# A change to a kernel

A Trainium2 kernel in raw Bass. Each change is traced through the code before it is run; then its result is given, and at the end why.

## The inputs

From the reference program:

~~~python
kernel_name = 'mk_vit_tower_cls_d2_tok_img1024_r4_85823e'
~~~

The reference program's inputs, by name, type and shape:

~~~text
x: float32 [8, 256, 64, 2]
cls_tok: float32 [1, 1, 256]
L0_tok_log_dt: float32 [256]
L0_tok_inv_A_real: float32 [256, 64]
L0_tok_A_imag: float32 [256, 64]
L0_tok_B_ri: float32 [256, 64, 2]
L0_attn_W_qkv: float32 [256, 768]
L0_attn_b_qkv: float32 [768]
L0_attn_W_proj: float32 [256, 256]
L0_attn_b_proj: float32 [256]
L0_ffn_Wr: float32 [256, 8]
L0_ffn_W1: float32 [8, 256, 384]
L0_ffn_W2: float32 [8, 384, 256]
L0_ffn_W3: float32 [8, 256, 384]
L1_attn_in_proj_w: float32 [768, 256]
L1_attn_in_proj_b: float32 [768]
L1_attn_out_proj_w: float32 [256, 256]
L1_attn_out_proj_b: float32 [256]
L1_attn_Qp_w: float32 [64, 256]
L1_attn_Qp_b: float32 [64]
L1_attn_Kp_w: float32 [64, 256]
L1_attn_Kp_b: float32 [64]
L1_attn_Vp_w: float32 [256, 256]
L1_attn_Vp_b: float32 [256]
L1_attn_lam: float32 []
L1_attn_ff1_w: float32 [1024, 256]
L1_attn_ff1_b: float32 [1024]
L1_attn_ff2_w: float32 [256, 1024]
L1_attn_ff2_b: float32 [256]
L1_attn_ln1_g: float32 [256]
L1_attn_ln1_b: float32 [256]
L1_attn_ln2_g: float32 [256]
L1_attn_ln2_b: float32 [256]
L1_ffn_w_gate: float32 [704, 256]
L1_ffn_w_up: float32 [704, 256]
L1_ffn_w_down: float32 [256, 704]
~~~

## The kernel

This version passes the check below. Parts that the changes do not touch are left out, as marked.

~~~python
import math
from contextlib import ExitStack
import concourse.bass as bass
from concourse import mybir
ALU = mybir.AluOpType
ACT = mybir.ActivationFunctionType
AX = mybir.AxisListType
F32 = mybir.dt.float32
I32 = mybir.dt.int32
U32 = mybir.dt.uint32
ds = bass.ds
P = 128
BATCH = 8
HID = 256
SEQ = 256
# ... lines 16 to 18 left out
TILES = BATCH * 2 + 1
# ... lines 20 to 24 left out
        self.base, self.before, self.n = 0, 0, 0
    def begin(self):
        self.before, self.n = self.base + self.n, 0
# ... lines 28 to 37 left out
    def wait(self):
        self.eng.wait_ge(self.sem, self.base + self.n)
# ... lines 40 to 58 left out
def accurate_exp(nc, s, x, n, p):
    ts, stt = nc.vector.tensor_scalar, nc.vector.scalar_tensor_tensor
# ... lines 61 to 66 left out
    s(stt(x, p, -LN2_HIGH, x, ALU.mult, ALU.add))
    s.wait()
    s(stt(x, p, -LN2_LOW, x, ALU.mult, ALU.add))
# ... lines 70 to 73 left out
    for k in range(6, 0, -1):
        s(stt(p, p, 1.0 / math.factorial(k), x, ALU.add, ALU.mult))
        s.wait()
    s(stt(x, p, 1.0, n, ALU.add, ALU.mult))
    s.wait()
def tokenizer(nc, mem, io, loads, sem, sb, pb):
# ... lines 80 to 103 left out
    ps = pb("tk_ps", [P, 8, 512])
# ... lines 105 to 122 left out
    with nc.Block() as block:
# ... lines 124 to 260 left out
        def _(dve):
            s = Steps(dve, vst)
            tt, ts, stt = nc.vector.tensor_tensor, nc.vector.tensor_scalar, nc.vector.scalar_tensor_tensor
# ... lines 264 to 266 left out
            s(stt(zr, decay, -0.5, dt, ALU.mult, ALU.mult))
            s(stt(zi, frequency[:, :], 0.5, dt, ALU.mult, ALU.mult))
# ... lines 269 to 284 left out
            s(stt(Q[:, 1, :, 1], zi, 2.0, rden, ALU.mult, ALU.mult))
            s.wait()
            dve.sem_inc(chain, 1)
            def grow(m, j, lo, n, parts):
                hs = slice(lo, lo + n)
# ... lines 290 to 310 left out
            s(stt(W16[:, 1], Q[:, 0, :, 8], 2.0, W[:, 1], ALU.mult, ALU.mult))
# ... lines 312 to 359 left out
        def _(pe):
            def products(k, p, first):
# ... lines 362 to 369 left out
                for i in range(HB // 2):
                    for r in range(2):
                        for j in range(2):
                            for q in range(2):
                                rows = slice(q * NST, (q + 1) * NST)
                                outs = slice((2 * j + q) * NB, (2 * j + q + 1) * NB)
# ... lines 376 to 387 left out
            for g in range(BATCH):
                for a in range(NA):
                    for j in range(2):
                        half = slice(j * HH, (j + 1) * HH)
# ... lines 392 to 394 left out
def aggregate(nc, mem, tiles=range(TILES)):
    for t in tiles:
        nc.vector.bn_aggr(mem["mv"][:, t, :], mem["bn"][:, t, :])
def reciprocal_deviation(nc, pool, mem, s, ranges=(slice(0, TILES),)):
    mv, rstd, mhalf = mem["mv"], mem["rstd"], mem["mhalf"]
    for r in ranges:
        s(nc.gpsimd.tensor_scalar(rstd[:, r], mv[:, r, 1], LN_EPS, None, ALU.add))
        s(nc.gpsimd.memset(mhalf[:, r], -0.5))
    s.wait()
    for r in ranges:
        s(nc.gpsimd.tensor_tensor(rstd[:, r], rstd[:, r], mhalf[:, r], ALU.pow))
    s.wait()
def shift(nc, pool, mem, s, ranges=(slice(0, TILES),)):
    for r in ranges:
        s(nc.gpsimd.tensor_tensor(mem["nmr"][:, r], mem["mv"][:, r, 0], mem["rstd"][:, r], ALU.mult))
    s.wait()
    for r in ranges:
        s(nc.gpsimd.tensor_scalar(mem["nmr"][:, r], mem["nmr"][:, r], -1.0, None, ALU.mult))
    s.wait()
# ... lines 414 to 420 left out
def normalise(nc, mem, t, out):
    h, mv, rstd = mem["h"], mem["mv"], mem["rstd"]
    if isinstance(t, int):
        src, m, r = h[:, t, :], mv[:, t, 0:1], rstd[:, t:t + 1]
    else:
        src, m, r = h[:, ds(t, 1), :], mv[:, ds(t, 1), 0], rstd[:, ds(t, 1)]
# ... lines 427 to 436 left out
def banded_scores(nc, s, S, T):
    tt, stt = nc.vector.tensor_tensor, nc.vector.scalar_tensor_tensor
    s(stt(T[0], T[0], 0.1, T[1], ALU.add, ALU.add))
# ... lines 440 to 445 left out
def banded_attention(nc, mem, w, d, loads, sem, sb, pb):
# ... lines 447 to 457 left out
    S = sb("ba_s", [P, 2, 2, TOK])
# ... lines 459 to 468 left out
    ROWS = 32
    ptm = sb("ba_ptm", [P, 2, BATCH, ROWS])
# ... lines 471 to 473 left out
    ps = pb("ba_ps", [P, 8, 512])
    XB, QB, KB, VB, CB, YB = 0, 1, 3, 5, 6, 7
    names = ("xn_ready", "x_ps", "xt_ready", "xc_ready", "q_ps", "k_ps", "qk_sb", "v_ps", "v_sb", "s_ps",
# ... lines 477 to 481 left out
    FIRST, REST = (slice(0, 2), slice(CLS, TILES)), (slice(2, CLS),)
    with nc.Block() as block:
# ... lines 484 to 494 left out
        def _(pool):
# ... lines 496 to 498 left out
            reciprocal_deviation(nc, pool, mem, s, FIRST)
# ... lines 500 to 510 left out
            for u in range(2):
                front(u, u)
                with_bias(u, u)
                if u == 0:
                    pool.wait_ge(z["stat_rest"], 1)
                    reciprocal_deviation(nc, pool, mem, s, REST)
# ... lines 517 to 528 left out
            reciprocal_deviation(nc, pool, mem, s, (slice(0, CLS),))
        @block.scalar
        def _(act):
# ... lines 532 to 586 left out
            nc.scalar.activation(ptm[:, :, :, :].rearrange("p c b m -> p c (b m)")[:, :, 0:(ROWS + 1) * (BATCH - 1) + 1:ROWS + 1],
# ... lines 588 to 595 left out
        def _(dve):
            s = Steps(dve, z["vst"], 16)
            tt, ts, stt = nc.vector.tensor_tensor, nc.vector.tensor_scalar, nc.vector.scalar_tensor_tensor
            def measure(tiles, done):
                for t in tiles:
                    s(nc.vector.bn_stats(mem["bn"][:, t, :], h[:, t, :]))
                s.wait()
                for t in tiles:
                    s(nc.vector.bn_aggr(mem["mv"][:, t, :], mem["bn"][:, t, :]))
# ... lines 605 to 614 left out
            def values(u):
                dve.wait_ge(z["v_ps"], u + 1)
                tt(v[:, ds(u, 1), :, :] if not isinstance(u, int) else v[:, u],
                   ps[:, VB, :].rearrange("p (c d) -> p c d", c=2), bc(w["bv"][:, :], 1, 2), ALU.add
                   ).then_inc(z["v_sb"], 1)
            def output(u, p):
# ... lines 621 to 624 left out
                for t in range(2):
                    s(stt(on[:, t, :], vc[:, ds(u, 1), :], E[:, p, t, 0:1], ps[:, VB, t * SEQ:(t + 1) * SEQ],
# ... lines 627 to 632 left out
            def add(u, p):
# ... lines 634 to 639 left out
                for t in range(2):
                    s(nc.vector.bn_stats(mem["bn"][:, ds(2 * u + t, 1), :], h[:, ds(2 * u + t, 1), :]))
                s.wait()
            BAND, FINISH = 8, 8
            def body(u, p, first, more):
# ... lines 645 to 654 left out
                if more:
                    values(u + 1)
# ... lines 657 to 661 left out
            nc.vector.tensor_reduce(sel[:, :], ident[:, :].rearrange("p (g m) -> p m g", m=ROWS)[:, 0:BATCH, :], AX.X, ALU.add
# ... lines 663 to 668 left out
            values(0)
# ... lines 670 to 691 left out
            aggregate(nc, mem, range(CLS - 1))
            nc.vector.bn_aggr(mem["mv"][:, CLS - 1, :], mem["bn"][:, CLS - 1, :]).then_inc(z["mv_ready"], 1)
# ... lines 694 to 696 left out
            s(nc.vector.bn_stats(mem["bn"][:, CLS, :], h[:, CLS, :]))
            s.wait()
            aggregate(nc, mem, (CLS,))
        @block.tensor
        def _(pe):
# ... lines 702 to 725 left out
            def values(u, p):
                for t in range(2):
                    for k in range(KC):
                        last = nc.tensor.matmul(ps[:, VB, t * SEQ:(t + 1) * SEQ], xT[:, p, k, 1 + t * P:1 + (t + 1) * P],
                                                w["qkv"][:, k, 2 * SEQ:3 * SEQ],
                                                start=(k == 0), stop=(k == KC - 1))
                last.then_inc(z["v_ps"], 1)
# ... lines 733 to 800 left out
            def body(u, p, first, more):
# ... lines 802 to 814 left out
                values(u + 1, 1 - p)
# ... lines 816 to 823 left out
            values(0, 0)
# ... lines 825 to 833 left out
            for b in range(BATCH):
                for c in range(2):
                    g = ROWS * ((2 * b + c) % 4)
                    last = nc.tensor.matmul(ps[g:g + ROWS, VB, 0:SEQ], ptm[:, c, b, :], v[:, b, c, :],
# ... lines 838 to 868 left out
def routed_experts(nc, mem, w, d, loads, sem, sb, pb):
# ... lines 870 to 882 left out
    before = sb("ex_before", [P, P])
# ... lines 884 to 922 left out
    ps = pb("ex_ps", [P, 8, 512])
# ... lines 924 to 928 left out
    names = ("norm_ready", "pst", "vst", "fetched", "xn_ready", "x_ps", "xs_ready", "lg_ps", "const_ready", "d_ready",
# ... lines 930 to 936 left out
    with nc.Block() as block:
# ... lines 938 to 965 left out
        def _(pool):
# ... lines 967 to 983 left out
            reciprocal_deviation(nc, pool, mem, s, (slice(CLS, TILES),))
            pool.sem_inc(z["norm_ready"], 1)
# ... lines 986 to 1029 left out
        def _(dve):
            tt, ts, stt = nc.vector.tensor_tensor, nc.vector.tensor_scalar, nc.vector.scalar_tensor_tensor
# ... lines 1032 to 1034 left out
            def rows_normalised(u):
                if u == BATCH:
                    dve.wait_ge(z["norm_ready"], 1)
# ... lines 1038 to 1095 left out
            FIRST, REST = slice(0, FULL), slice(FULL, NT)
# ... lines 1097 to 1136 left out
            def other_rows():
                s(nc.vector.tensor_reduce(begin[:, REST], behind[:, REST, :], AX.X, ALU.add))
                s.wait()
                s(stt(begin[:, REST], nth[:, 0:NT - FULL], off[:, 1, 0:1], begin[:, REST], ALU.add, ALU.add))
# ... lines 1141 to 1148 left out
            def packing():
                s(stt(delta[:, :], cum[:, 0:NE], float(P), base[:, :], ALU.mult, ALU.subtract))
                s(stt(jump[:, :], ahead[:, :], -float(FULL), cum[:, 0:NE], ALU.add, ALU.add))
                s(stt(limit[:, :], used[:, :], float(P), base[:, :], ALU.mult, ALU.add))
# ... lines 1153 to 1336 left out
def fused_attention(nc, mem, w, d, loads, sem, sb, pb):
    ident, zt, h = mem["ident"], mem["z"], mem["h"]
    pos_i, share, y_rows = mem["pos_i"], mem["share"], d["y_rows"]
    NH, DH, R, KEEP, FILL = 16, 16, 64, 51, 5
# ... lines 1341 to 1344 left out
    LONG = 16 * TOK
# ... lines 1346 to 1348 left out
    ROWS = 4 * DH
# ... lines 1350 to 1360 left out
    ks = sb("fa_ks", [P, 2, LONG + 1], F32R)
# ... lines 1362 to 1400 left out
    sg = sb("fa_sg", [P, 2])
    sbo = sb("fa_sbo", [P, SEQ])
    dm = sb("fa_dm", [P, KC, NH])
    got = sb("fa_got", [P, 2, 2, SEQ])
    late = got[0:BATCH].rearrange("p t a n -> p (t a n)")
    E2c, WKc, s2c = late[:, 0:W5], late[:, W5:2 * W5], late[:, 2 * W5:2 * W5 + TOK]
    at = sb("fa_at", [P, 2, 2], U32)
    bs, av, dev = sb("fa_bs", [P, 2, 6]), sb("fa_av", [P, 2, 2]), sb("fa_dev", [P, 2, 2])
    v2all = qs[:, 0, 0:BATCH * 2 * SEQ].bitcast(F32).rearrange(
        "p (b c n) -> p b c n", b=BATCH, c=2)
    ps = pb("fa_ps", [P, 8, 512])
    SB, ST, CB, FB = 0, 4, 6, 7
    names = ("norm_ready", "pst", "vst", "vtop", "vfin", "ast", "sig_ready", "w_ready", "wo_ready", "sbo_ps", "sbo_ready", "const_ready",
             "xnc_ready", "xct_ps", "xct_sb", "vc_ps", "vc_ready", "vc_out", "vc_in", "v2c_in", "xn_ready", "zb_ready", "x_ps", "x_taken",
             "q_ps", "q_taken", "k_ps", "k_taken", "qh_ready", "kh_ready", "ql_ready", "kl_ready", "blk_ready", "vblk_ready",
             "q_out", "k_out", "q_in", "k_in", "q2_ps", "q2_taken", "v_ps", "va_taken", "v2_taken", "v2_out", "cq_ps", "mc_ready",
             "pc_ready", "s2row_ready", "s2row_out", "s_ps", "max_done", "nmh_ready", "nms_ready", "mt_ps", "mt_taken", "m_in", "pt_ps",
             "pt_taken", "s2_ps", "m2_ready", "e2_ready", "wk_done", "wk_ready", "wt_ps", "wt_taken", "wc_ps", "wc_taken", "ck_ps",
# ... lines 1419 to 1425 stand in the diff
    TURNED_AT = {0: (0,), 1: (1,), 2: (2, 3), 3: (4,), 4: (5,), 5: (6,), 6: (7, 8), 7: (9,), 8: (10,), 9: (11,), 10: (12,),
                 11: (13,), 12: (14,), 13: (15,)}
    HEADS_AT = {10: (0, 1), 11: (2, 3), 12: (4, 5), 13: (6, 7), 14: (8, 9), 15: (10, 11), 16: (12, 13), 17: (14, 15)}
    MAXES_AT = {11: (0, 1), 12: (2, 3), 13: (4, 5), 14: (6, 7), 15: (8, 9), 16: (10, 11), 17: (12, 13, 14, 15)}
    def bank(j):
        return SB + 2 * (j % 2)
    def staged(eng, body):
        for u in range(BATCH):
            body(u, u % 2, u == 0, u + 1 < BATCH, u + 2 < BATCH, u + 3 < BATCH)
    def slots(strips):
        return strips[:, :, 0:LONG].rearrange("r p (h n) -> r p h n", h=NH)
    def head(j, lo, n):
        return slice(j * TOK + lo, j * TOK + lo + n)
    def group(g):
        return slice(8 * g, 8 * g + 8)
    with nc.Block() as block:
        @block.sync
        def _(sp):
# ... lines 1444 to 1464 left out
            def strips_in(u, p, part, out, read):
# ... lines 1466 to 1475 left out
                else:
                    for i in range(4):
                        sp.dma_start(ks[DH * i:DH * (i + 1), p, 0:LONG].bitcast(F32), src[i // 2]).then_inc(z[read], 16)
            def first_strips_in(part, half):
                cols = slice(half * LONG // 2, (half + 1) * LONG // 2)
                src = d["fa_qk"][part, 0][:, :, NH // 2 * half:NH // 2 * (half + 1), :].rearrange("a d h n -> a d (h n)")
                done = z["half_in"] if half == 0 else z[("q_in", "k_in")[part]]
# ... lines 1483 to 1486 left out
                else:
                    for i in range(4):
                        sp.dma_start(ks[DH * i:DH * (i + 1), 0, cols].bitcast(F32), src[i // 2]).then_inc(done, 16)
# ... lines 1490 to 1498 left out
            def values_out(u, p):
                sp.wait_ge(z["v2_taken"], 2 * u + 2)
# ... lines 1501 to 1524 left out
            def all_class_scores():
                sp.wait_ge(z["s2row_out"], 16 * BATCH)
                sp.wait_ge(z["mixed"], BATCH + 1)
# ... lines 1528 to 1569 left out
            sp.wait_ge(z["vc_out"], 16)
            class_values(0, 0)
            sparse_class_values(0, 0)
            class_scores(0)
            max_rows(0, 0, 0)
            values_out(0, 0)
            for u in range(BATCH):
                body(u, u % 2, u + 1 < BATCH)
            sp.wait_ge(z["fetched"], 16 * len(loads))
        @block.gpsimd
        def _(pool):
            s = Steps(pool, z["pst"])
            g = nc.gpsimd
            def step(ins):
                s(ins)
                s.wait()
# ... lines 1586 to 1600 stand in the diff
                if not isinstance(u, int) or u:
                    pool.wait_ge(z["xn_ready"], u)
                pool.sem_inc(z["pool_go"], 1)
                ps_(g.tensor_scalar(dev[:, 0], av[:, :, 1], LN_EPS, None, ALU.add))
                ps_.wait()
                ps_(g.tensor_tensor(dev[:, 0], dev[:, 0], mem["mhalf"][:, 0:2], ALU.pow))
                ps_.wait()
                ps_(g.tensor_tensor(dev[:, 1], av[:, :, 0], dev[:, 0], ALU.mult))
                ps_.wait()
                pool.sem_inc(z["pool_go"], 1)
# ... lines 1611 to 1619 stand in the diff
            step(g.memset(dm[:, :, :], 1.0))
            step(g.affine_select(out=dm[:, :, :], in_=dm[:, :, :], compare_op=ALU.is_ge, fill=0.0, base=0,
                                 pattern=[[128, KC], [-16, NH]], channel_multiplier=1))
            step(g.affine_select(out=dm[:, :, :], in_=dm[:, :, :], compare_op=ALU.is_ge, fill=0.0, base=15,
                                 pattern=[[-128, KC], [16, NH]], channel_multiplier=-1))
            pool.wait_ge(z["mixed"], 1)
            step(g.memset(mem["mhalf"][:, 0:2], -0.5))
            reciprocal_deviation(nc, pool, mem, s, (slice(CLS, TILES),))
            shift(nc, pool, mem, s, (slice(CLS, TILES),))
            pool.sem_inc(z["normc_ready"], 1)
            deviations(0)
            routed_rows(1)
            def base(u):
                pool.wait_ge(z["xn_ready"], u + 1)
                g.tensor_tensor(zt[:, ds(2 * u, 2), :], xn[:, :, :], bc(sbo[:, :], 1, 2), ALU.add
                                ).then_inc(z["zb_ready"], 1)
# ... lines 1636 to 1671 left out
            def body(u, p, first, more, two, three):
# ... lines 1673 to 1684 left out
                if three:
                    routed_rows(u + 3)
# ... lines 1687 to 1692 left out
            step(g.tensor_scalar(w["o"][:, :, :], w["o"][:, :, :], sg[:, 0:1], None, ALU.mult))
            pool.sem_inc(z["wo_ready"], 1)
            clear_spent(pool, mem)
            pool.wait_ge(z["sbo_ready"], 1)
            base(0)
            pool.wait_ge(z["xnc_ready"], 1)
            step(g.memset(zt[:, CLS, :], 0.0))
            step(g.tensor_tensor(zt[0:BATCH, CLS, :], xnc[0:BATCH, :], sbo[0:BATCH, :], ALU.add))
            step(g.memset(vblk[:, :, :, :], 0.0))
            step(g.tensor_copy(vblk[0:NH, 0, :, DH], ident[0:NH, 0:NH]))
            step(g.tensor_copy(vblk[0:NH, 1, :, DH], ident[0:NH, 0:NH]))
            deviations(1)
            low_maxima(0, 0)
            routed_rows(2)
            low_maxima(0, 1)
# ... lines 1708 to 1713 stand in the diff
            cp(sg[:, 1:2], w["lam"][:, :], ACT.Exp, scale=-1.0).then_inc(z["ast"], 1)
            act.wait_ge(z["const_ready"], 1)
            for p in range(2):
                cp(qs[ROWS:P, p, :], v2c[ROWS:P, 0, 0:1].broadcast_to([P - ROWS, LONG]), ACT.Copy
                   ).then_inc(z["qrows_ready"], 1)
            act.wait_ge(z["normc_ready"], 1)
            normalised(nc, mem, h, CLS, xnc[:, :]).then_inc(z["xnc_ready"], 1)
            def rows(u):
                if not isinstance(u, int) or u:
                    act.wait_ge(z["zb_ready"], u)
                    act.wait_ge(z["x_ps"], u)
                act.wait_ge(z["norm_ready"], u + 1)
                for t in range(2):
                    last = cp(xn[:, t, :], h[:, ds(2 * u + t, 1), :].rearrange("p o n -> p (o n)"), ACT.Identity, bias=dev[:, 1, t:t + 1],
                              scale=dev[:, 0, t:t + 1])
# ... lines 1729 to 1741 left out
                       ).then_inc(z["q_taken"], 1)
            def keys(u):
                if not isinstance(u, int) or u:
                    act.wait_ge(z["kl_ready"], u)
                    act.wait_ge(z["blk_ready"], 2 * u)
                for c in range(KC):
                    act.wait_ge(z["k_ps"], KC * u + c + 1)
                    cp(kf[:, c, :], ps[:, SB + 2 + c, 0:TOK], ACT.Identity, bias=w["bqk"][:, KC + c:KC + c + 1]
                       ).then_inc(z["k_taken"], 1)
            def sparse_operands(u):
                act.wait_ge(z["q2_ps"], 2 * u + 1)
                cp(q2[0:R, :], ps[0:R, SB, 0:TOK], ACT.Identity, bias=w["bq2"][:, 0:1], scale=0.125
                   ).then_inc(z["q2_taken"], 1)
                act.wait_ge(z["q2_ps"], 2 * u + 2)
                cp(k2[0:R, :], ps[0:R, SB + 1, 0:TOK], ACT.Identity, bias=w["bq2"][:, 1:2]).then_inc(z["q2_taken"], 1)
# ... lines 1757 to 1763 stand in the diff
                act.wait_ge(z["mc_ready"], u + 1)
                if not isinstance(u, int) or u:
                    act.wait_ge(z["pt_ps"], u)
                cp(pc[:, :], ps[0:NH, SB, 0:TOK], ACT.Exp, bias=nmc[:, 0:1]).then_inc(z["pc_ready"], 1)
                if not isinstance(u, int) or u:
                    act.wait_ge(z["s2row_out"], 16 * u)
                cp(s2row[:, :], ps[0:1, SB + 1, 0:TOK], ACT.Copy).then_inc(z["s2row_ready"], 1)
                act.wait_ge(z["pc_ready"], u + 1)
                if not isinstance(u, int) or u >= 2:
                    act.wait_ge(z["quad_ps"], QUADS * (u - 1))
                cp(e0T[0:NH, p, SEQ:TOK], pc[:, 0:1], ACT.Copy).then_inc(z["e0_ready"], 1)
            def turned_class_probs(u, p):
                act.wait_ge(z["pt_ps"], u + 1)
                cp(pcT[:, p, :, :], ps[:, FB, 0:2 * NH].rearrange("p (c h) -> p c h", c=2), ACT.Copy
                   ).then_inc(z["pt_taken"], 1)
# ... lines 1779 to 1786 left out
            def probs(u, j):
# ... lines 1788 to 1790 left out
                cp(eT[:, j % 8, :], ps[:, ST + j % 2, :], ACT.Exp).then_inc(z["e_ready"], 1)
# ... lines 1792 to 1797 left out
            def sparse_probs(u):
# ... lines 1799 to 1801 left out
                for t in range(2):
                    last = cp(E2[:, t, 0:TOK], ps[:, ST + t, 0:TOK], ACT.Exp, bias=nm2[:, t:t + 1],
# ... lines 1804 to 1817 left out
            def body(u, p, first, more, two, three):
# ... lines 1819 to 1840 left out
                if more:
                    values(u + 1, 1 - p, 0)
# ... lines 1843 to 1847 left out
                if more:
                    values(u + 1, 1 - p, 1)
# ... lines 1850 to 1875 left out
            values(0, 0, 0)
            values(0, 0, 1)
# ... lines 1878 to 1886 left out
        def _(dve):
            tt, ts, stt = nc.vector.tensor_tensor, nc.vector.tensor_scalar, nc.vector.scalar_tensor_tensor
# ... lines 1889 to 1900 left out
            s(ts(sg[:, 0:1], sg[:, 1:2], 1.0, None, ALU.add))
            s.wait()
            s(nc.vector.reciprocal(sg[:, 0:1], sg[:, 0:1]))
            s.wait()
            s(ts(sg[:, 1:2], sg[:, 0:1], -1.0, 1.0, ALU.mult, ALU.add))
            s.wait()
            dve.sem_inc(z["sig_ready"], 1)
            def mix_class():
                rows = slice(0, BATCH)
                dve.wait_ge(z["got_c"], 32)
                for a in range(2):
                    s(stt(h[rows, CLS, :], xn[rows, a, :], share[rows, a, CLS:TILES], h[rows, CLS, :], ALU.mult, ALU.add))
                    s.wait()
                s(nc.vector.bn_stats(mem["bn"][:, CLS, :], h[:, CLS, :]))
                s.wait()
                nc.vector.bn_aggr(mem["mv"][:, CLS, :], mem["bn"][:, CLS, :]).then_inc(z["mixed"], 1)
            def mix(u, part):
                if part == 0:
                    mx.unit(u)
                    dve.wait_ge(z["got_in"], 64 * (u + 1))
                elif part == 2:
                    if not isinstance(u, int) or u:
                        dve.wait_ge(z["norm_ready"], u)
# ... lines 1924 to 1927 left out
                    return
                mx.wait()
                if part == 3:
                    dve.sem_inc(z["dve_go"], 1)
                    for t in range(2):
                        last = nc.vector.bn_aggr(av[:, t, :], bs[:, t, :])
                    last.then_inc(z["mixed"], 1)
                    mx.end()
                    return
                for t in range(2):
                    tile = ds(2 * u + t, 1)
                    mx(stt(h[:, tile, :], got[:, t, part, :].unsqueeze(1), share[:, part, tile], h[:, tile, :], ALU.mult,
                           ALU.add))
            def mix_all(u):
                for part in range(4):
# ... lines 1943 to 1951 stand in the diff
            s.wait()
            dve.sem_inc(z["const_ready"], 1)
            TOP_STEPS = 2 * (2 * ROUNDS + 1) + 2 * 5
            st = Steps(dve, z["vtop"], TOP_STEPS)
            def high_queries(u, p):
                if not isinstance(u, int) or u:
                    dve.wait_ge(z["q_out"], 64 * u)
                dve.wait_ge(z["q_taken"], KC * (u + 1))
                high_part(nc.vector, qhl[:, 0], qf[:, p]).then_inc(z["qh_ready"], 1)
            def high_keys(u):
                if not isinstance(u, int) or u:
                    dve.wait_ge(z["k_out"], 64 * u)
                dve.wait_ge(z["k_taken"], KC * (u + 1))
                high_part(nc.vector, khl[:, 0], kf[:, :, :]).then_inc(z["kh_ready"], 1)
            def values(u, p, t):
# ... lines 1967 to 1973 stand in the diff
                    dve.wait_ge(z["pc_ready"], u)
                dve.wait_ge(z["cq_ps"], u + 1)
                nc.vector.tensor_reduce(nmc[:, :], ps[0:NH, SB, 0:TOK], AX.X, ALU.max, negate=True
                                        ).then_inc(z["mc_ready"], 1)
            def head_max(u, j):
                if j == 0 and (not isinstance(u, int) or u):
                    dve.wait_ge(z["ck_ps"], u)
                    dve.wait_ge(z["nms_ready"], 2 * u)
                dve.wait_ge(z["s_ps"], N * u + j + 1)
                b = bank(j)
                nc.vector.tensor_reduce(nm[:, :, j], ps[:, b:b + 2, 0:TOK], AX.X, ALU.max, negate=True
                                        ).then_inc(z["max_done"], 1)
            def high_maxima(u, k):
                if not isinstance(u, int) or u:
                    dve.wait_ge(z["mt_ps"], 2 * u + k - 1)
                dve.wait_ge(z["max_done"], N * u + 8 * k + 8)
                high_part(nc.vector, nms[:, :, k, 0], nm[:, :, group(k)]).then_inc(z["nmh_ready"], 1)
            def sparse_max(u):
# ... lines 1992 to 1994 left out
                nc.vector.tensor_reduce(nm2[:, :], ps[:, ST:ST + 2, 0:TOK], AX.X, ALU.max, negate=True
# ... lines 1996 to 2008 left out
            def kept_weights(s, src, dst, total, keptv, rv, om):
                s(stt(dst, dst, -1.5, src, ALU.is_lt, ALU.mult))
# ... lines 2011 to 2013 left out
                s(stt(keptv, total, 1e-9, keptv, ALU.mult, ALU.add))
# ... lines 2015 to 2025 left out
            def keep_weights(u, t):
                kept_weights(st, E2[:, t, 0:TOK], WK[:, t, 0:TOK], sums2[:, t:t + 1], kept[:, t:t + 1], r2[:, t:t + 1],
                             sg[:, 1:2])
# ... lines 2029 to 2039 left out
            def statistics(u):
                dve.wait_ge(z["z_added"], u + 1)
                for t in range(2):
                    nc.vector.bn_stats(mem["bn"][:, ds(2 * u + t, 1), :], zt[:, ds(2 * u + t, 1), :]
# ... lines 2044 to 2050 left out
            def class_row_weights():
                dve.wait_ge(z["e2c_ready"], 1)
                B8 = slice(0, BATCH)
                for r in range(ROUNDS):
                    keep_round(s, r, E2c[:, :], WKc[:, :], top[B8, :], rep[B8, :])
                kept_weights(s, E2c[:, 0:TOK], WKc[:, 0:TOK], sums2c[:, 0:1], kept[B8, 0:1], r2c[:, 0:1], sg[B8, 1:2])
# ... lines 2057 to 2065 left out
            def body(u, p, first, more, two, three):
                st.unit(u)
                rounds = iter([(t, r) for t in range(2) for r in range(ROUNDS)])
                for sl in range(SLOTS):
# ... lines 2070 to 2072 left out
                        high_queries(u + 1, 1 - p)
                    if sl == 1 and two:
                        mix(u + 2, 1)
                    if sl == 1 and more:
                        high_keys(u + 1)
                    if sl in (5, 6) and two:
                        mix(u + 2, sl - 3)
                    if sl == 6 and not first:
                        add_attention(u - 1)
                    if sl == 7 and not first:
                        statistics(u - 1)
                    if sl == 8 and more:
                        class_max(u + 1)
                    elif sl == 8:
                        class_row_max()
                    if sl == 8 and more:
# ... lines 2089 to 2097 stand in the diff
                                sparse_max(u + 1)
                    for _ in range(ROUNDS_AT.get(sl, 0)):
                        t, r = next(rounds)
                        keep(u, t, r)
                        if r == ROUNDS - 1:
                            keep_weights(u, t)
                if not more:
                    class_row_weights()
                shares(u)
                st.end()
# ... lines 2108 to 2117 stand in the diff
               ).then_inc(z["vc_ready"], 1)
# ... lines 2119 to 2124 stand in the diff
                    high_maxima(0, j // 8)
                if j == 9:
# ... lines 2127 to 2133 stand in the diff
            s(tt(zt[0:BATCH, CLS, :], zt[0:BATCH, CLS, :], ps[0:BATCH, SB + 2, 0:SEQ], ALU.add))
            s.wait()
            s(nc.vector.bn_stats(mem["bn"][:, CLS, :], zt[:, CLS, :]))
            s.wait()
            dve.wait_ge(z["vfin"], 2 * BATCH)
            aggregate(nc, mem, range(2 * BATCH - 2, TILES))
        @block.tensor
        def _(pe):
            mm = nc.tensor.matmul
            def turn_rows(u):
                pe.wait_ge(z["xn_ready"], u + 1)
                if not isinstance(u, int) or u:
                    pe.wait_ge(z["mt_taken"], 2 * u - 1)
                for k in range(KC):
                    for t in range(2):
                        last = nc.tensor.transpose(ps[:, FB, k * 2 * P + t * P:k * 2 * P + (t + 1) * P],
# ... lines 2150 to 2168 left out
            def values(u, t):
                if t == 0 and isinstance(u, int) and u == 0:
                    pe.wait_ge(z["x_taken"], 1)
                elif t == 0 and isinstance(u, int) and u == 1:
                    pe.wait_ge(z["e0_ready"], 2)
                elif t == 0:
                    pe.wait_ge(z["z_added"], u - 1)
                else:
                    pe.wait_ge(z["va_taken"], 2 * u + 1)
                    pe.wait_ge(z["v2_taken"], 2 * u + 1)
                for k in range(KC):
                    last = mm(ps[:, FB, :], xT[:, k, 1 + t * P:1 + (t + 1) * P], w["v"][:, k, :], start=(k == 0),
                              stop=(k == KC - 1))
                last.then_inc(z["v_ps"], 1)
            def class_query(u):
                pe.wait_ge(z["q2_taken"], 2 * u + 2)
                pe.wait_ge(z["blk_ready"], 2 * u + 2)
                for c in range(KC):
                    mm(ps[0:NH, SB, 0:TOK], qblk[:, c, :], kf[:, c, :], start=(c == 0), stop=(c == KC - 1))
                mm(ps[0:1, SB + 1, 0:TOK], q2[0:R, 0:1], k2[0:R, :], start=True, stop=True).then_inc(z["cq_ps"], 1)
            def head_scores(u, p, j):
                by_halves = isinstance(u, int) and u == 0
                if by_halves and j == 0:
                    pe.wait_ge(z["half_in"], 96)
# ... lines 2193 to 2195 left out
                if j == 0:
                    pe.wait_ge(z["k_taken"], KC * (u + 1))
                    if isinstance(u, int) and u == 0:
                        pe.wait_ge(z["const_ready"], 2)
                        pe.wait_ge(z["qrows_ready"], 2)
# ... lines 2201 to 2205 left out
                for t in range(2):
                    last = mm(ps[:, b + t, 0:WID], qs[0:TOPS, p, head(j, 1 + t * P, P)], ks[0:TOPS, p, head(j, 0, WID)],
                              start=True, stop=True)
                last.then_inc(z["s_ps"], 1)
            def sparse_scores(u):
                if isinstance(u, int) and u == 0:
                    pe.wait_ge(z["sbo_ready"], 1)
# ... lines 2213 to 2215 left out
                for t in range(2):
                    last = mm(ps[:, ST + t, 0:TOK], q2[:, 1 + t * P:1 + (t + 1) * P], k2[:, :], start=True, stop=True)
                last.then_inc(z["s2_ps"], 1)
            def turn_class_probs(u):
                pe.wait_ge(z["pc_ready"], u + 1)
                pe.wait_ge(z["va_taken"], 2 * u + 2)
                pe.wait_ge(z["v2_taken"], 2 * u + 2)
# ... lines 2223 to 2249 left out
            def turned_scores(u, p, j):
# ... lines 2251 to 2258 left out
                for c in range(2):
                    last = mm(ps[:, ST + j % 2, c * SEQ:(c + 1) * SEQ], ks[:, p, head(j, 1 + c * P, P)],
# ... lines 2261 to 2297 left out
            def project(u, p, done=False):
# ... lines 2299 to 2303 left out
                pe.wait_ge(z["v2_taken"], 2 * u + 2)
                pe.wait_ge(z["v2c_in"], 16 * (u + 1))
                for t in range(2):
                    dst, cols = ps[:, FB, t * SEQ:(t + 1) * SEQ], slice(t * P, (t + 1) * P)
# ... lines 2308 to 2327 left out
            def body(u, p, first, more, two, three):
                for sl in range(SLOTS):
# ... lines 2330 to 2344 left out
                    if sl == 8 and more:
                        class_query(u + 1)
                    if sl in (8, 10) and more:
                        values(u + 1, (sl - 8) // 2)
# ... lines 2349 to 2359 left out
                        for j in HEADS_AT.get(sl, ()):
                            head_scores(u + 1, 1 - p, j)
                            if j == 9:
                                sparse_scores(u + 1)
                    if sl == 17 and two:
                        turn_rows(u + 2)
            pe.wait_ge(z["xnc_ready"], 1)
            for k in range(KC):
                last = nc.tensor.transpose(ps[:, CB, k * BATCH:(k + 1) * BATCH], xnc[0:BATCH, k * P:(k + 1) * P],
                                           ident[0:BATCH, 0:BATCH])
            last.then_inc(z["xct_ps"], 1)
            turn_rows(0)
            projected(0, 0, "q_ps")
            projected(0, 1, "k_ps")
            sparse_operands(0)
# ... lines 2375 to 2388 stand in the diff
                if j == 9:
                    sparse_scores(0)
                    turn_maxima(0, 0, True)
            turn_rows(1)
            staged(pe, body)
            project(BATCH - 1, 1, True)
            pe.wait_ge(z["cc_ready"], BATCH)
            for c in range(QUADS):
                last = mm(ps[0:BATCH, SB + 2, 0:SEQ], ccT[:, c, :], w["o"][:, c, :], start=False, stop=(c == QUADS - 1))
            last.then_inc(z["yc_ps"], 1)
def feed_forward(nc, mem, w, weights, own, loads, sem, sb, pb):
    h, zt, ident, mv, bn = mem["h"], mem["z"], mem["ident"], mem["mv"], mem["bn"]
    FF = 1024
    NF = FF // P
    x = sb("ff_x", [P, 2, SEQ])
    xT = sb("ff_xT", [P, 2, KC, P])
# ... lines 2405 to 2415 left out
    ps = pb("ff_ps", [P, 8, 512])
    XB, HB, YB = 0, 2, 6
    names = ("norm_ready", "xn_ready", "x_ps", "xt_ready", "xb_ready", "hid_ps", "hid_ready", "y_ps", "ag_ready",
# ... lines 2419 to 2425 left out
        return min(max(u - 1, 0), PARTS) if isinstance(u, int) else u - 1
    def part(u):
        return raw[:, (u - 1) * NB:u * NB, :] if isinstance(u, int) else raw[:, ds((u - 1) * NB, NB), :]
    with nc.Block() as block:
        @block.sync
        def _(sp):
            sp.dma_start(*own[-1]).then_inc(z["columns_in"], 16)
            for name, (dst, src) in zip(("f1_in", "f2_in"), weights):
                sp.dma_start(dst, src).then_inc(z[name], 16)
            for dst, src in own[:-1]:
                sp.dma_start(dst, src).then_inc(z["own_in"], 16)
            for dst, src in loads:
                sp.dma_start(dst, src).then_inc(z["fetched"], 16)
            if loads:
                sp.wait_ge(z["fetched"], 16 * len(loads))
# ... lines 2441 to 2450 stand in the diff
            s.wait()
            def with_bias(u, p):
                pool.wait_ge(z["xn_ready"], u + 1)
                if not isinstance(u, int) or u >= 2:
                    pool.wait_ge(z["y_read"], u - 1)
                s(nc.gpsimd.tensor_tensor(xb[:, p, :], x[:, p, :], w["g1"][:, :], ALU.mult))
                s.wait()
                nc.gpsimd.tensor_tensor(xb[:, p, :], xb[:, p, :], w["c2"][:, :], ALU.add).then_inc(z["xb_ready"], 1)
            def held(u, p):
                if not isinstance(u, int) or u >= 2:
                    pool.wait_ge(z["h_done"], u - 1)
                nc.gpsimd.tensor_tensor(hb[:, p, :], tile_of(h, u), w["b2"][:, :], ALU.add
                                        ).then_inc(z["hb_ready"], 1)
            def body(u, p):
                s.base, s.n = s.before + 3 * u + ROUNDED * parts_before(u), 0
                if not isinstance(u, int) or u + 1 < TILES:
# ... lines 2467 to 2492 left out
        def _(act):
# ... lines 2494 to 2498 left out
            def turned(u, p):
                act.wait_ge(z["x_ps"], u + 1)
                for k in range(KC):
                    last = nc.scalar.activation(xT[:, p, k, :], ps[:, XB + p, k * P:(k + 1) * P], ACT.Identity,
                                                bias=w["gb1"][:, 1, k:k + 1], scale=w["gb1"][:, 0, k:k + 1])
                last.then_inc(z["xt_ready"], 1)
            def hidden(u, p):
                act.wait_ge(z["hid_ps"], u + 1)
                for f in range(NF):
                    nc.scalar.activation(hid[:, p, f, :], ps[:, HB + 2 * p + f // 4, (f % 4) * P:(f % 4 + 1) * P],
                                         ACT.Relu, bias=w["c1"][:, f:f + 1]).then_inc(z["hid_ready"], 1)
            def body(u, p, first, more):
                if not isinstance(u, int) or u + 2 < TILES:
                    centred(u + 2, p)
                if more:
# ... lines 2514 to 2523 stand in the diff
            hidden(0, 0)
            pipelined(act, TILES, body)
        @block.vector
        def _(dve):
            s = Steps(dve, z["vst"])
            tt, stt = nc.vector.tensor_tensor, nc.vector.scalar_tensor_tensor
            def finish(u, p):
                dve.wait_ge(z["dev_ready"], u + 1)
                dve.wait_ge(z["hb_ready"], u + 1)
                y = ps[:, YB + p, 0:SEQ]
                s(stt(y, y, ag[:, p, 0:1], w["g2"][:, :], ALU.subtract, ALU.mult))
                s.wait()
                s(stt(tile_of(h, u), y, dev[:, p:p + 1], hb[:, p, :], ALU.mult, ALU.add))
                s.wait()
                dve.sem_inc(z["h_done"], 1)
                s(nc.vector.bn_stats(tile_of(bn, u), tile_of(h, u)))
            def sums(u, p):
# ... lines 2541 to 2549 left out
                s(nc.vector.bn_aggr(ag[:, p, :], st[:, p, :]))
# ... lines 2551 to 2572 left out
            aggregate(nc, mem)
# ... lines 2574 to 2639 left out
def quantised_ffn(nc, mem, w, out, sem, sb, pb):
# ... lines 2641 to 2661 left out
    ps = pb("qf_ps", [P, 8, 512])
# ... lines 2663 to 2667 left out
    names = ("norm_ready", "xn_ready", "vst", "pst", "wt_ps", "wt_act", "wt_dve", "xg_ready", "xq_ready", "x_ps",
# ... lines 2669 to 2698 left out
    with nc.Block() as block:
# ... lines 2700 to 2709 left out
        def _(pool):
            s = Steps(pool, z["pst"])
            for some in (slice(0, 2), slice(2, TILES)):
                reciprocal_deviation(nc, pool, mem, s, (some,))
                shift(nc, pool, mem, s, (some,))
                pool.sem_inc(z["norm_ready"], 1)
# ... lines 2716 to 2736 left out
        def _(act):
# ... lines 2738 to 2742 left out
            act.wait_ge(z["norm_ready"], 1)
            centred(0, 0)
            centred(1, 1)
            act.wait_ge(z["norm_ready"], 2)
# ... lines 2747 to 2783 left out
        def _(dve):
# ... lines 2785 to 2824 left out
            def both_grids(u, p):
                xs, xts, xms = blocks(x[:, p, :]), blocks(xt[:, p, :]), blocks(xm[:, p, :])
                hs, hts, hms = blocks(hid[:, :]), blocks(ht[:, p, :]), blocks(hm[:, p, :])
                stt = nc.vector.scalar_tensor_tensor
# ... lines 2829 to 2845 left out
                x_shares = s(stt(xts, xs, 1.0 - 2.0 ** -24, bc(xiv, 2, BLK), ALU.mult, ALU.mult))
# ... lines 2847 to 2853 left out
                h_shares = s(stt(hts, hs, 1.0 - 2.0 ** -24, bc(hiv, 2, BLK), ALU.mult, ALU.mult))
# ... lines 2855 to 2957 left out
def vision_tower(nc, d, out):
    with ExitStack() as top:
# ... lines 2960 to 2975 left out
        mem = {"h": keep("h", [P, TILES, SEQ]), "ident": keep("ident", [P, P]),
               "mv": keep("mv", [P, TILES, 2]), "bn": keep("bn", [P, TILES, 6]),
# ... lines 2978 to 2980 left out
        wf = {"qk": keep("wf_qk", [P, KC, 2 * SEQ]), "qk2": keep("wf_qk2", [P, KC, P]),
# ... lines 2982 to 2984 left out
              "bo": keep("wf_bo", [P, SEQ]), "lam": keep("wf_lam", [P, 1])}
        load_f = [(wf["qk"][:, :, :], d["qk"].rearrange("(k p) n -> p k n", p=P)),
# ... lines 2987 to 2992 left out
                  (wf["bo"][:, :], d["L1_attn_out_proj_b"].partition_broadcast(P)),
# ... lines 2994 to 3041 left out
def layouts(inputs):
    import numpy as np
    a = {k: np.asarray(v) for k, v in inputs.items()}
    mixed = np.arange(P).reshape(2, 8, 8).transpose(1, 0, 2).reshape(P)
    def by_state(v):
        return np.ascontiguousarray(v.reshape(2, P, NST)[:, mixed].transpose(0, 2, 1).reshape(P, P))
# ... lines 3048 to 3059 left out
    d = {"qk": turned(in_w[:2 * SEQ]), "b_in": turned(in_b[:2 * SEQ].reshape(2 * KC, P)),
# ... lines 3061 to 3069 left out
         "x": np.ascontiguousarray(a["x"].reshape(BATCH, 2, P, NST, 2)[:, :, mixed].transpose(4, 1, 3, 0, 2)
                                   .reshape(2, P, BATCH, P)),
         "L0_tok_B_ri": np.stack([by_state(a["L0_tok_B_ri"][:, :, r]) for r in range(2)]),
         "L0_tok_log_dt": np.ascontiguousarray(a["L0_tok_log_dt"].reshape(2, P)[:, mixed].reshape(-1)),
# ... lines 3074 to 3099 left out
~~~

## The check

Each version is built for the chip and then run in the instruction-level simulator with its race detector on. The run must end, and the outputs must be finite and agree with the reference within bounds. A version can fail by a data race, a semaphore race, a deadlock, NaN or inf, wrong values, a read of memory that it has not written, or a refusal by the build. The simulator fills memory that was never written with NaN and refuses most reads of bytes that still belong to an earlier tile. The race detector takes semaphore waits and drains, with what follows from them, as order. Queue order serves between TensorE's matmuls and transposes, except in the row-tile case below; on another engine it does not order a compute instruction's write after an earlier compute instruction's read, whatever the distance. It also counts as data races, when nothing orders them, two engines on one PSUM bank and 32-partition quadrant, reads included; two matmuls from different row tiles of one tiling mode into one bank and quadrant; and two Pool instructions in which different Q7 cores both read or both write the same 16 partitions, the cores being counted from each operand's start partition. A wait on an engine's compute instruction covers its earlier compute instructions. Most reads of SBUF or PSUM bytes last written under another tensor's name are refused, padding included.

## Change 1, to the kernel above

~~~diff
--- before.py
+++ after.py
@@ -1419,7 +1419,7 @@
              "e0_ready", "st_ps", "e_ready", "quad_ps", "cx_taken", "sm_out", "sm_in", "rs_ready", "rs_out",
              "rsb_in", "cn_ready", "cc_ready", "proj_ps", "z_added", "fetched", "s2c_in", "m2c_ready", "e2c_ready", "wkc_ready",
              "wct_ps", "wcm_ready", "v2_in", "yc_ps", "dve_go", "pool_go", "pe_go",
-             "at_ready", "qrows_ready", "half_in", "got_c", "got_in", "vcomb", "mixed", "pnorm", "normc_ready")
+             "at_ready", "early_stats", "qrows_ready", "half_in", "got_c", "got_in", "vcomb", "mixed", "pnorm", "normc_ready")
     z = {n: sem("fa_" + n, n in ("got_c", "got_in")) for n in names}
     ROUNDS_AT = {0: 2, 2: 2, 3: 2, 4: 2, 5: 2, 6: 1, 7: 2, 8: 1}
     SLOTS = 18
@@ -1586,15 +1586,19 @@
             def gather(out, index, done):
                 g.indirect_dma_start(out=out, out_offset=None, in_=y_rows[:, :],
                                      in_offset=bass.IndirectOffsetOnAxis(ap=index, axis=0)).then_inc(z[done], 16)
-            def routed_rows(u):
+            def routed_index(u):
                 if not isinstance(u, int) or u:
                     pool.wait_ge(z["mixed"], u + 1)
                 g.tensor_copy(at[:, :, :], pos_i[:, :, ds(2 * u, 2)]).then_inc(z["at_ready"], 1)
+            def routed_gathers(u):
                 pool.wait_ge(z["at_ready"], u + 1)
                 pool.sem_inc(z["pool_go"], 1)
                 for t in range(2):
                     for a in range(2):
                         gather(got[:, t, a, :], at[:, a, t:t + 1], "got_in")
+            def routed_rows(u):
+                routed_index(u)
+                routed_gathers(u)
             def deviations(u):
                 ps_.unit(u)
                 pool.wait_ge(z["mixed"], u + 2)
@@ -1611,9 +1615,10 @@
                 g.tensor_scalar(dev[:, 1], dev[:, 1], -1.0, None, ALU.mult).then_inc(z["norm_ready"], 1)
                 ps_.end()
             ps_ = Steps(pool, z["pnorm"], 3)
+            routed_index(0)
             for a in range(2):
                 gather(xn[0:BATCH, a, :], pos_i[0:BATCH, a, CLS:TILES], "got_c")
-            routed_rows(0)
+            routed_gathers(0)
             step(g.tensor_scalar(w["bqk"][:, 0:KC], w["bqk"][:, 0:KC], 0.25, None, ALU.mult))
             step(g.tensor_scalar(w["bq2"][:, 0:1], w["bq2"][:, 0:1], 0.125, None, ALU.mult))
             pool.sem_inc(z["w_ready"], 1)
@@ -1708,6 +1713,9 @@
             class_values(0, 0)
             staged(pool, body)
             shared_context(BATCH - 1, 1)
+            pool.wait_ge(z["early_stats"], 1)
+            reciprocal_deviation(nc, pool, mem, s, (slice(0, 2 * BATCH - 2),))
+            shift(nc, pool, mem, s, (slice(0, 2 * BATCH - 2),))
         @block.scalar
         def _(act):
             cp = nc.scalar.activation
@@ -1757,7 +1765,7 @@
             def values(u, p, t):
                 if t == 0 and (not isinstance(u, int) or u >= 2):
                     act.wait_ge(z["quad_ps"], QUADS * (u - 1))
-                act.wait_ge(z["v_ps"], 2 * u + t + 1)
+                act.wait_ge(z["v2_taken"], 2 * u + t + 1)
                 cp(v[:, p, t, :, 0:DH], ps[:, FB, 0:SEQ].rearrange("p (h d) -> p h d", h=NH), ACT.Copy
                    ).then_inc(z["va_taken"], 1)
             def class_probs(u, p):
@@ -1943,9 +1951,10 @@
                     mix(u, part)
             mx = Steps(dve, z["vcomb"], 6)
             mix_class()
+            s(nc.vector.memset(ks[ROWS:P, 0, :].bitcast(F32), 1.0))
             mix_all(0)
             s(nc.vector.memset(v[:, :, :, :, DH:STRIP], 0.0))
-            s(nc.vector.memset(ks[ROWS:P, :, :].bitcast(F32), 1.0))
+            s(nc.vector.memset(ks[ROWS:P, 1, :].bitcast(F32), 1.0))
             s.wait()
             s(nc.vector.memset(v[:, :, :, :, DH:DH + 1], 1.0))
             s(nc.vector.memset(ks[0:ROWS, :, LONG:LONG + 1].bitcast(F32), 0.0))
@@ -1967,7 +1976,7 @@
                 if t == 0 and (not isinstance(u, int) or u >= 2):
                     dve.wait_ge(z["proj_ps"], u - 1)
                     dve.wait_ge(z["v2_out"], 16 * (u - 1))
-                dve.wait_ge(z["va_taken"], 2 * u + t + 1)
+                dve.wait_ge(z["v_ps"], 2 * u + t + 1)
                 tt(v2[:, p, t, :], ps[:, FB, SEQ:2 * SEQ], w["bv2"][:, :], ALU.add).then_inc(z["v2_taken"], 1)
             def class_max(u):
                 if not isinstance(u, int) or u:
@@ -2089,9 +2098,9 @@
                         values(u + 1, 1 - p, 0)
                     if more:
                         for j in MAXES_AT.get(sl, ()):
+                            if j == 0:
+                                values(u + 1, 1 - p, 1)
                             head_max(u + 1, j)
-                            if j == 1:
-                                values(u + 1, 1 - p, 1)
                             if j % 8 == 7:
                                 high_maxima(u + 1, j // 8)
                             if j == 9:
@@ -2108,10 +2117,6 @@
             high_queries(0, 0)
             high_keys(0)
             mix_all(1)
-            dve.wait_ge(z["sbo_ps"], 1)
-            s(stt(sbo[:, :], w["bo"][:, :], sg[:, 0:1], ps[:, ST + 1, 0:SEQ], ALU.mult, ALU.add))
-            s.wait()
-            dve.sem_inc(z["sbo_ready"], 1)
             dve.wait_ge(z["vc_ps"], 1)
             nc.vector.tensor_copy(vc8[:, 0:SEQ], ps[0:BATCH, ST, 0:SEQ]).then_inc(z["vc_ready"], 1)
             tt(vc8[:, SEQ:2 * SEQ], ps[0:BATCH, ST, SEQ:2 * SEQ], w["bv2"][0:BATCH, :], ALU.add
@@ -2119,6 +2124,10 @@
             values(0, 0, 0)
             values(0, 0, 1)
             class_max(0)
+            dve.wait_ge(z["sbo_ps"], 1)
+            s(stt(sbo[:, :], w["bo"][:, :], sg[:, 0:1], ps[:, ST + 1, 0:SEQ], ALU.mult, ALU.add))
+            s.wait()
+            dve.sem_inc(z["sbo_ready"], 1)
             for j in range(N):
                 head_max(0, j)
                 if j % 8 == 7:
@@ -2127,7 +2136,8 @@
                     sparse_max(0)
             staged(dve, body)
             dve.wait_ge(z["vfin"], 2 * BATCH - 2)
-            aggregate(nc, mem, range(2 * BATCH - 2))
+            aggregate(nc, mem, range(2 * BATCH - 3))
+            nc.vector.bn_aggr(mem["mv"][:, 2 * BATCH - 3, :], mem["bn"][:, 2 * BATCH - 3, :]).then_inc(z["early_stats"], 1)
             add_attention(BATCH - 1)
             statistics(BATCH - 1)
             dve.wait_ge(z["yc_ps"], 1)
@@ -2375,14 +2385,14 @@
             for k in range(KC):
                 last = mm(ps[0:BATCH, ST, :], xTc[:, k, :], w["v"][:, k, :], start=(k == 0), stop=(k == KC - 1))
             last.then_inc(z["vc_ps"], 1)
+            values(0, 0)
+            values(0, 1)
+            class_query(0)
             pe.wait_ge(z["wo_ready"], 1)
             for c in range(QUADS):
                 last = mm(ps[:, ST + 1, 0:SEQ], w["bvs"][:, c:c + 1].broadcast_to([P, P]), w["o"][:, c, :], start=(c == 0),
                           stop=(c == QUADS - 1))
             last.then_inc(z["sbo_ps"], 1)
-            values(0, 0)
-            values(0, 1)
-            class_query(0)
             turn_class_probs(0)
             for j in range(N):
                 head_scores(0, 0, j)
@@ -2441,10 +2451,9 @@
         @block.gpsimd
         def _(pool):
             s = Steps(pool, z["pst"])
-            for some in (slice(0, 2), slice(2, TILES)):
-                reciprocal_deviation(nc, pool, mem, s, (some,))
-                shift(nc, pool, mem, s, (some,))
-                pool.sem_inc(z["norm_ready"], 1)
+            reciprocal_deviation(nc, pool, mem, s, (slice(2 * BATCH - 2, TILES),))
+            shift(nc, pool, mem, s, (slice(2 * BATCH - 2, TILES),))
+            pool.sem_inc(z["norm_ready"], 1)
             clear_spent(pool, mem)
             pool.wait_ge(z["own_in"], 16 * len(own) - 16)
             s(nc.gpsimd.tensor_tensor(w["c2"][:, :], w["c2"][:, :], w["b1"][:, :], ALU.add))
@@ -2514,10 +2523,9 @@
                     hidden(u + 1, 1 - p)
                 if not isinstance(u, int) or u + 2 < TILES:
                     turned(u + 2, p)
-            act.wait_ge(z["norm_ready"], 1)
             centred(0, 0)
             centred(1, 1)
-            act.wait_ge(z["norm_ready"], 2)
+            act.wait_ge(z["norm_ready"], 1)
             act.wait_ge(z["columns_in"], 16)
             turned(0, 0)
             turned(1, 1)
~~~

### Trace

1. Hunks, in order.
 - `names` gains `early_stats`.
 - `routed_rows` splits into `routed_index` (`at`, `at_ready`) and `routed_gathers` (`got`, `got_in`, `pool_go`).
 - The `at` copy for unit 0 moves ahead of the `got_c` gathers.
 - Pool ends the fused block with `rstd`, `mhalf`, `nmr` columns 0:14.
 - ACT `values` waits `v2_taken`, and DVE `values` waits `v_ps` (bank FB = 7).
 - The `ks[64:128]` memset splits by slot 0/1.
 - DVE `values(u + 1, 1 - p, 1)` moves before `head_max(u + 1, 0)`.
 - The `sbo` sum moves after `class_max(0)` on DVE, and its matmuls move after `class_query(0)` on PE (bank ST+1 = 5).
 - The early aggregate increments `early_stats`.
 - Feed-forward's Pool computes only columns 14:17, and `norm_ready` peaks at 1.

2. Semaphore count. The printed fused names come to about 104 with the new one, and the Trainium skill gives 256 per NeuronCore. What the other phases hold at the same time is not printed; one more is a small growth.

3. Index split. For u = 0, `routed_index(0)` copies `pos_i[:, :, 0:2]` into `at` with no `mixed` wait, as before. The two class gathers read `pos_i` directly, so `at` is not theirs. `routed_gathers(0)` waits `at_ready` 1, adds `pool_go`, and issues four gathers. For u = 1 the copy overwrites `at` after `mixed` ≥ 2. That value comes from `mix_all(0)`, which waited `got_in` 64, so the gathers have finished with the old indices. All increments keep their totals.

4. FB, first trip. PE `values(0,0)` writes bank 7 after `x_taken` 1 and raises `v_ps` to 1. DVE reads columns 256:512 and raises `v2_taken` to 1. ACT waits `v2_taken` 1, reads 0:256, and raises `va_taken` to 1. PE `values(0,1)` waits `va_taken` 1 and `v2_taken` 1. The two readers never overlap on the bank. ACT's view of PE's write comes through DVE, which itself waited `v_ps`.

5. Did anything rely on `v2_taken` implying `va_taken`, which the old order gave? `project` prints `pe.wait_ge(z["v2_taken"], 2 * u + 2)` and no wait on `va_taken`, and writes FB. PE, however, runs `turn_class_probs(u)` after `values(u, 1)`, and it waits both `va_taken` and `v2_taken` at 2u+2. For unit 0 it stands in the printed prologue, ahead of `staged`. For later units its slot is left out. If it stands before the next FB use, as in the prologue, ACT's read is ordered. `values_out` waits `v2_taken` and by its name and its `v2_out` counter moves `v2`, which DVE writes; its DMA lines are left out.

6. Deadlock, middle trip, u = 3 preparing unit 4. PE slot 8 issues `class_query(4)` and then `values(4,0)`, the latter after `z_added` ≥ 3. DVE slot 8 runs `class_max(4)`, which needs `cq_ps` 5, issued earlier on PE, and then `values(4,·,0)` on `v_ps` 9. ACT follows on `v2_taken` 9. PE slot 10 `values(4,1)` waits `va_taken` 9 and `v2_taken` 9, then raises `v_ps` to 10.
 At slot 11 DVE takes that half before `head_max(4,0)`, and ACT follows on 10. The move is earlier than the old place, so the new ACT-on-DVE edge does not sit behind two head maxima. PE issues `values` before heads 0 and 1 in slot 10, so DVE does not wait on something behind it. For unit 1, PE waits `e0_ready` 2. That needs only `class_max(1)`, which precedes DVE's `values`. The last trip, u = 7, has `more` false and none of this.

7. `sbo` chain. Pool blocks on `sbo_ready` before `base(0)`, `deviations(1)` and `low_maxima`. `sbo_ready` now needs `class_max(0)`, hence `cq_ps` 1, hence `q2_taken` 2 and `blk_ready` 2. Could `blk_ready` come from Pool after that wait? Pool's prologue from the `w["o"]` scaling through `staged` is printed without a gap and raises no `blk_ready`, so its source lies earlier or on another engine.
 `cq_ps` also needs `values(0,1)`, hence `va_taken` 1 from ACT `values(0,0,0)`. ACT `rows(1)` waits `zb_ready` 1, which follows `sbo_ready`. If it preceded `values(0,0,0)` there would be a cycle. ACT's prologue is left out on both sides of `values(0, 0, 0)`, so the point stays open. PE places `turn_rows(1)` only after all the heads, so nothing printed needs `rows(1)` that early.

8. `wo_ready` on PE now comes after `class_query(0)`. Pool raises it before its `sbo_ready` wait, and `sig_ready` is raised near the start of DVE's program. `mix_all(1)`, ahead of the values, needs `got_in` 128 and `norm_ready` 1, both from Pool's `deviations(0)`/`routed_rows(1)`, printed before. No loop appears.

9. Bank 5. The `sbo` matmuls write it and DVE reads it after `sbo_ps`. `sparse_scores(0)` writes banks 4 and 5 after `sbo_ready`. Since DVE now reads `vc8` out of bank 4 before `sbo`, and `s.wait()` precedes the increment, that wait covers more than it did. Heads use banks 0 to 3.

10. `ks`. Slot 0's memset is issued before `mix_all(0)` and slot 1's after; both count on `s`, and `s.wait()` precedes `const_ready`. The strip DMAs write rows 0:64 only. Both slots still receive 1.0 over all 4113 columns. `mix` counts on `mx`, a separate semaphore, so `s` is undisturbed.

11. Early statistics. `vfin` ≥ 14 covers tiles 0 to 13; `range(13)` plus tile 13 makes 14 aggregates, and the last raises `early_stats`. Pool's wait on it covers the earlier ones. Pool writes `rstd`, `nmr` 0:14. ACT's class row uses column 16, and the later DVE aggregates write `mv` 14:17, so the columns are disjoint. The `mhalf` memset follows `deviations`' `pow`, whose step is waited on. `shared_context(7)` is issued before Pool blocks.

12. Feed-forward. Columns 14, 15 and 16 come from `slice(14, 17)`; 0:14 come from the block before. `centred(0,0)` and `centred(1,1)` read columns 0 and 1 with no wait. The block boundary must order them, and it already carries DVE's last `mv` into feed-forward's Pool with no semaphore. Pool's `shift` ends in `s.wait()`, so those writes are complete there. `centred(2,·)` runs after `norm_ready` 1. Both old `norm_ready` waits on ACT were rewritten; any wait for 2 in left-out lines cannot be seen. Pool's `s.before` is derived from running counts, so fewer steps do no harm.

13. Weighing. No printed line gives a fault. The riskiest new access is DVE and ACT on bank 7 in swapped order, closed by ACT's `v2_taken` wait and by PE's double wait. The residual risk is a deadlock through unseen ACT prologue order around `sbo_ready`. The forecast is a pass.

Verdict before the run: it passes the check (chance of passing: 80 in 100).

### Result

The version passed the check.

## Why change 1 passed

A near version failed with a data race:

~~~text
RaceCondition: Single-core race (core 0)
READ(mv) without proper synchronization with prior op WRITE(mv) which is DVE instruction #1249, but this READ is only synchronized with DVE instructions through #1248.
Prior Instruction I-10515 : DVE BNStatsAggregate wait:S[fa_vfin]>=14 out=[dt.float32@mv_set:[[34, 128], [1, 2]]] in=[dt.float32@bn_set:[[102, 128], [1, 6]]] 
[cut]
~~~

From that version to this one:

~~~diff
--- before.py
+++ after.py
@@ -2137,6 +2137,6 @@
             staged(dve, body)
             dve.wait_ge(z["vfin"], 2 * BATCH - 2)
-            aggregate(nc, mem, range(2 * BATCH - 2))
-            dve.sem_inc(z["early_stats"], 1)
+            aggregate(nc, mem, range(2 * BATCH - 3))
+            nc.vector.bn_aggr(mem["mv"][:, 2 * BATCH - 3, :], mem["bn"][:, 2 * BATCH - 3, :]).then_inc(z["early_stats"], 1)
             add_attention(BATCH - 1)
             statistics(BATCH - 1)
~~~

The riskiest spot is the new handover of statistics from DVE to Pool. After `pool.wait_ge(z["early_stats"], 1)`, Pool's `reciprocal_deviation` reads `mv` columns 0 to 13, which 14 DVE aggregates write. In the passing version the increment sits on the last of them, the `bn_aggr` of tile `2 * BATCH - 3` = 13, through `.then_inc(z["early_stats"], 1)`. The check's rule that a wait on an engine's compute instruction covers its earlier compute instructions extends it to tiles 0 to 12.

The near version ran the same 14 aggregates, then a separate `dve.sem_inc(z["early_stats"], 1)`, with no wait between. Its message says the read of `mv` is synchronised only through DVE #1248, while the write is #1249. That write carries `wait:S[fa_vfin]>=14`, so it is likely the first aggregate after the wait: the bare increment ordered none of them. The reader is cut off; likely it is Pool's `LN_EPS` add.

The message confirms it for the checker. On a chip the near version could read stale statistics; not run.

The trace in hindsight. The forecast was right. Step 11 decided it: "the last raises `early_stats`. Pool's wait on it covers the earlier ones" is the protection that the near version lacked, though the trace did not contrast it with a bare increment and ranked bank 7 as riskier.

Step 6 is false in "That needs only `class_max(1)`": `e0_ready` 2 comes from ACT's `class_keys(0)`, which waits `ck_ps` 1.

Step 7's "raises no `blk_ready`" rests on helpers called there, such as `low_maxima` and `class_values`, whose bodies are left out. Steps 5, 7 and 12 left doubts on unseen lines: the later place of `turn_class_probs`, ACT's prologue order, and a possible remaining wait for `norm_ready` 2. The pass settles these for the simulator.

To carry over. When a change adds a semaphore so that another engine can read compute results early, check that the increment is attached to the last producing instruction or to a later compute instruction of its engine, or that a wait on its completion or an explicit drain precedes a separate `sem_inc`.
